# A change to a kernel

A Trainium2 kernel in raw Bass. Each change is traced through the code before it is run; then its result is given, and at the end why.

## The inputs

From the reference program:

~~~python
kernel_name = 'mk_seq_postln_d1_jaxref_r4_5cb9ad'
_drawn_inputs = setup_inputs
def setup_inputs(seed: int=0):
    np.random.seed(seed)
    _w = jnp.asarray
    def _L0_attn_setup():
        import jax, jax.numpy as jnp
        import numpy as np
        B, S, E, H = (2, 512, 256, 16)
        D = E // H
        key = jax.random.key(seed)
        ks = jax.random.split(key, 8)
        hidden_states = jax.random.normal(ks[0], (B, S, E), dtype=jnp.float32)
        Wq = jax.random.normal(ks[1], (E, E), dtype=jnp.float32) * 0.02
        Wk = jax.random.normal(ks[2], (E, E), dtype=jnp.float32) * 0.02
        Wv = jax.random.normal(ks[3], (E, E), dtype=jnp.float32) * 0.02
        bq = jnp.zeros((E,), jnp.float32)
        bk = jnp.zeros((E,), jnp.float32)
        bv = jnp.zeros((E,), jnp.float32)
        eye = jnp.eye(E, dtype=jnp.float32)
        Wfq = eye + jax.random.normal(ks[4], (E, E), dtype=jnp.float32) * 0.02
        Wfk = eye + jax.random.normal(ks[5], (E, E), dtype=jnp.float32) * 0.02
        bfq = jnp.zeros((E,), jnp.float32)
        bfk = jnp.zeros((E,), jnp.float32)
        return dict(hidden_states=hidden_states, Wq=Wq, bq=bq, Wk=Wk, bk=bk, Wv=Wv, bv=bv, Wfq=Wfq, bfq=bfq, Wfk=Wfk, bfk=bfk)
    _L0_attn_in = _L0_attn_setup()
    def _L0_ffn_setup():
        import jax, jax.numpy as jnp
        import numpy as np
        B, S, D, T = (4, 1024, 256, 8)
        key = jax.random.key(seed)
        k1, k2, k3, k4 = jax.random.split(key, 4)
        x = jax.random.normal(k1, (B, S, D), dtype=jnp.float32)
        tile_sigs = jax.random.normal(k2, (T, D), dtype=jnp.float32)
        bound = 1.0 / np.sqrt(D)
        W = jax.random.uniform(k3, (T, D, D), minval=-bound, maxval=bound, dtype=jnp.float32)
        b = jax.random.uniform(k4, (T, D), minval=-bound, maxval=bound, dtype=jnp.float32)
        return {'x': x, 'tile_sigs': tile_sigs, 'W': W, 'b': b}
    _L0_ffn_in = _L0_ffn_setup()
    _d = {'L0_attn_hidden_states': _L0_attn_in['hidden_states'], 'L0_attn_Wq': _L0_attn_in['Wq'], 'L0_attn_bq': _L0_attn_in['bq'], 'L0_attn_Wk': _L0_attn_in['Wk'], 'L0_attn_bk': _L0_attn_in['bk'], 'L0_attn_Wv': _L0_attn_in['Wv'], 'L0_attn_bv': _L0_attn_in['bv'], 'L0_attn_Wfq': _L0_attn_in['Wfq'], 'L0_attn_bfq': _L0_attn_in['bfq'], 'L0_attn_Wfk': _L0_attn_in['Wfk'], 'L0_attn_bfk': _L0_attn_in['bfk'], 'L0_ffn_tile_sigs': _L0_ffn_in['tile_sigs'], 'L0_ffn_W': _L0_ffn_in['W'], 'L0_ffn_b': _L0_ffn_in['b']}
    _x0 = _d['L0_attn_hidden_states']
    _d['L0_attn_hidden_states'] = jax.random.normal(jax.random.fold_in(jax.random.key(seed), 1), (4, 1024, 256), dtype=_x0.dtype)
    del _x0
    return _d
def setup_inputs(seed=0):
    import zlib
    import numpy as np
    out = dict(_drawn_inputs(seed))
    spreads = {'L0_attn_bq': (0.0, 0.8),
     'L0_attn_bk': (0.0, 0.723),
     'L0_attn_bv': (0.0, 0.1),
     'L0_attn_bfq': (0.0, 0.414),
     'L0_attn_bfk': (0.0, 0.8)}
    factors = {'L0_attn_Wq': 3.13, 'L0_attn_Wfq': 3.15}
    for name, (base, spread) in spreads.items():
        noise = np.random.default_rng([zlib.crc32(name.encode()), seed]).standard_normal(out[name].shape)
        drawn = base * np.exp(spread * noise) if base else spread * noise
        out[name] = jnp.asarray(drawn.astype(out[name].dtype))
    for name, factor in factors.items():
        out[name] = (out[name] * factor).astype(out[name].dtype)
    return out
~~~

## The kernel

This version passes the check below. Parts that the changes do not touch are left out, as marked.

~~~python
from contextlib import ExitStack
import concourse.bass as bass
from concourse import mybir
F32 = mybir.dt.float32
F32R = mybir.dt.float32r
F16 = mybir.dt.float16
I32 = mybir.dt.int32
ALU = mybir.AluOpType
ACT = mybir.ActivationFunctionType
AX = mybir.AxisListType.X
P = 128
HEADS = 16
EPS = 1e-5
BATCH = 8
CHUNK = 4
NT = 32
def front_slot(t):
    return 2 * t
def pair_slot(p):
    return 4 * p + 20
def ctx_slot(t):
    return pair_slot(t // 2) + (1 if t % 2 == 0 else 3)
def kv_slot(b):
    return front_slot(BATCH * b + BATCH - 1) + 5
def g_slot(t):
    b = t // BATCH
    return max(front_slot(t) + 3, kv_slot(b - 1) + 2 if b else 0)
GROUP_SIZES = [8, 4, 4, 4, 4, 4, 4]
GROUP_FIRST = [sum(GROUP_SIZES[:g]) for g in range(len(GROUP_SIZES))]
GROUP_MOST = max(GROUP_SIZES)
def group_slot(g):
    return pair_slot((GROUP_FIRST[g] + GROUP_SIZES[g]) // 2 - 1)
CUTS = [16, 24, 28, 32]
ROW_TILES = [8, 8, 4, 19]
PHASE_FIRST = [sum(ROW_TILES[:k]) for k in range(len(CUTS))]
WORD = 8
WORD_FIRST = [sum(-(-c // WORD) for c in ROW_TILES[:k]) for k in range(len(CUTS) + 1)]
EXPERT_TILES = 39
GROUP = 4
CUT_GROUP = [max(g for g in range(len(GROUP_SIZES)) if GROUP_FIRST[g] < c) for c in CUTS]
EARLY_SLOT = 72
PACED = 12
SLOTS = 150
def c_slot(n):
    return EARLY_SLOT + 2 * n if n < PACED else EARLY_SLOT + 2 * PACED + n - PACED
def group_of(n):
    return range(n - n % GROUP, min(n - n % GROUP + GROUP, EXPERT_TILES))
def ends_group(n):
    return n == group_of(n)[-1]
def group_cols(n):
    return slice(group_of(n)[0], group_of(n)[-1] + 1)
NORM_SLOTS = []
for _n in range(EXPERT_TILES):
    _slot = c_slot(group_of(_n)[-1]) + 6 + (_n % GROUP) * (2 if _n < PACED - GROUP else 1)
    NORM_SLOTS.append(max([_slot] + [other + 1 for other in NORM_SLOTS[-1:]]))
def norm_slot(n):
    return NORM_SLOTS[n]
def at(slot_of, count, lag=0):
    out = {}
    for i in range(count):
        out.setdefault(slot_of(i) + lag, []).append(i)
    return out
def build(nc, x, xT, Wq, Wk, WfqT, WfkT, WvT, bq, bk, bv, bfq, bfk, sigsT, W, b, out):
    N, E = x.shape
    X = W.shape[0]
    BATCHES = 4
    assert NT == N // P == BATCHES * BATCH and E == 2 * P
    assert EXPERT_TILES == (N + X * (P - 1)) // P == sum(ROW_TILES)
    for cut, first, count in zip(CUTS[:-1], PHASE_FIRST, ROW_TILES):
        assert first + count <= (cut * P - X * (P - P // P) + X - 1) // P
    HW = E // HEADS
    HH = HEADS // 2
    KVW = P + HH
    ROW = E + 8
    REGION = N + P
    FILL = X * REGION
    WORDS = WORD_FIRST[-1]
    MOST = 24
    PAIRS = NT // 2
    XT_RING, X_RING, E_RING, ET_RING, Y_RING, XS_RING = 4, 16, 4, 11, 8, 8
    rows = nc.dram_tensor("routed_rows", (FILL + P, ROW), F32, kind="Internal").ap()
    with ExitStack() as ctx:
        def sb(name, shape, dt=F32):
            return ctx.enter_context(nc.sbuf_tensor(name, shape, dt))
        def sem(name):
            return ctx.enter_context(nc.semaphore(name))
        def sems(name, n):
            return [sem(f"{name}{i}") for i in range(n)]
# ... lines 89 to 104 left out
        before = sb("before", [P, P], F16)
        ones = sb("ones", [P, P], F16)
        one_col = sb("one_col", [P, 1])
        ones_x = sb("ones_x", [P, X])
# ... lines 109 to 116 left out
        place_value = sb("place_value", [P, WORD])
        filler = sb("filler", [P, ROW])
        neg_s = sb("neg_s", [P, 3, 2, E])
        neg_max = sb("neg_max", [P, 3, 2])
# ... lines 121 to 133 left out
        y = sb("y", [P, Y_RING, E])
        stats = sb("stats", [P, NT, 6])
        mv = sb("mv", [P, NT, 2])
        lnv = sb("lnv", [P, NT])
        rstd = sb("rstd", [P, NT])
        nmr = sb("nmr", [P, NT])
        x1 = sb("x1", [P, NT, ROW])
        x1T = sb("x1T", [P, 2, 2, 2, P])
        best = sb("best", [P, GROUP_MOST])
# ... lines 143 to 145 left out
        at_row = sb("at_row", [P, GROUP_MOST, X])
        row_of = sb("row_of", [P, NT], I32)
        count_i = sb("count_i", [P, X], I32)
        tiles_i = sb("tiles_i", [P, X], I32)
# ... lines 150 to 158 left out
        off_f = sb("off_f", [P, MOST])
        exp_f = sb("exp_f", [P, MOST])
        packed = sb("packed", [P, MOST])
        packed_f = sb("packed_f", [P, MOST // WORD])
        row_tab = sb("row_tab", [P, EXPERT_TILES + WORD], I32)
        expert_tab = sb("expert_tab", [P, WORDS], I32)
        pad_tab = sb("pad_tab", [P, X], I32)
        xs = sb("xs", [P, XS_RING, ROW])
        xs_id = sb("xs_id", [P, EXPERT_TILES], I32)
        xsT = sb("xsT", [P, 4, 2, P])
        yc = sb("yc", [P, Y_RING, E])
        c_stats = sb("c_stats", [P, EXPERT_TILES, 6])
        c_mv = sb("c_mv", [P, EXPERT_TILES, 2])
        c_lnv = sb("c_lnv", [P, EXPERT_TILES])
        c_rstd = sb("c_rstd", [P, EXPERT_TILES])
        c_nmr = sb("c_nmr", [P, EXPERT_TILES])
        o_sb = sb("o_sb", [P, Y_RING, E])
        assert X ** WORD <= 1 << 24
        low = [ctx.enter_context(nc.psum_tensor(f"bank{i}", [P, 512], F32)) for i in range(3)]
        pair_banks = ctx.enter_context(nc.psum_tensor("pair_banks", [P, 2, 512], F32))
        high = [ctx.enter_context(nc.psum_tensor(f"bank{i}", [P, 512], F32)) for i in range(5, 8)]
        bank = low + [pair_banks[:, i, :] for i in range(2)] + high
        fold_ps, fold_row_ps = bank[2][:, :], bank[6][:, 0:E]
        proj_ps = [bank[i][:, :].rearrange("p (k e) -> p k e", k=2) for i in range(2)]
        eT_ps = bank[2][:, 0:E].rearrange("p (c t) -> p c t", c=2)
        ctx_pair = pair_banks[:, :, 0:2 * KVW].rearrange("p t (h e) -> p t h e", h=2)
        x1T_ps = bank[5][:, :].rearrange("p (t c n) -> p t c n", t=2, c=2)
        score_ps = bank[6][:, 0:GROUP_MOST * X].rearrange("p (t e) -> p t e", t=GROUP_MOST)
        rank_ps = bank[6][:, GROUP_MOST * X:2 * GROUP_MOST * X].rearrange("p (t e) -> p t e", t=GROUP_MOST)
        count_ps = bank[6][:, 2 * GROUP_MOST * X:2 * GROUP_MOST * X + X]
        gT_ps = bank[7][:, :].rearrange("p (c e) -> p c e", c=2)
        kv_ps = bank[7][:, 0:E].rearrange("p (h e) -> p h e", h=2)
        ksum_ps = bank[7][:, E:E + 2]
        def f_bank(n):
            return n % 2 if n < PHASE_FIRST[-1] else (0, 1, 3)[n % 3]
        def xsT_bank(n):
            return (2, 7)[n % 2] if n < PHASE_FIRST[-1] else (2, 7, 4)[n % 3]
        def last_in_bank(bank_of, n):
            same = [m for m in range(n) if bank_of(m) == bank_of(n)]
            return same[-1] if same else None
        def f_ps(n):
            return bank[f_bank(n)][:, 0:E]
        def xsT_ps(n):
            return bank[xsT_bank(n)][:, 0:E].rearrange("p (c t) -> p c t", c=2)
        wk_loaded, wq_loaded, wv_loaded = sem("wk_loaded"), sem("wq_loaded"), sem("wv_loaded")
        sigs_loaded, wx_loaded, fill_stored = sem("sigs_loaded"), sem("wx_loaded"), sem("fill_stored")
        ones_ready, consts, consts_v = sem("ones_ready"), sem("consts"), sem("consts_v")
        sign_step, sign_ready, prep, w_ready = sem("sign_step"), sem("sign_ready"), sem("prep"), sem("w_ready")
        b_widened, fold_ready, fold_high, fold_saved = sem("b_widened"), sem("fold_ready"), sem("fold_high"), sem("fold_saved")
        xT_loaded, x_loaded = sems("xT_loaded", 2), sems("x_loaded", X_RING // CHUNK)
        xTs_high, xTs_ready = sem("xTs_high"), sem("xTs_ready")
        proj_ready, neg_ready, exp_ready = sem("proj_ready"), sem("neg_ready"), sem("exp_ready")
        rz_ready, ekn_ready, g_done, esum_ready = sem("rz_ready"), sem("ekn_ready"), sem("g_done"), sem("esum_ready")
        gT_saved, kv_ready, ksum_ready = sem("gT_saved"), sem("kv_ready"), sem("ksum_ready")
        kv_biased, kvd_ready = sem("kv_biased"), sem("kvd_ready")
        eT_ready, eT_saved, ctx_ready = sem("eT_ready"), sem("eT_saved"), sem("ctx_ready")
        rden_ready, ctxn_ready, y_ready = sem("rden_ready"), sem("ctxn_ready"), sem("y_ready")
        stats_ready, mv_ready, lnv_ready = sem("stats_ready"), sem("mv_ready"), sem("lnv_ready")
        rstd_ready, nmr_ready, x1_ready = sem("rstd_ready"), sem("nmr_ready"), sem("x1_ready")
        x1T_ready, x1T_saved, scored = sem("x1T_ready"), sem("x1T_saved"), sem("scored")
        best_ready, is_best_ready, ranked_best = sem("best_ready"), sem("is_best_ready"), sem("ranked_best")
        first_ready, onehot_ready, rank_ready = sem("first_ready"), sem("onehot_ready"), sem("rank_ready")
# ... lines 221 to 223 left out
        row_tab_ready, expert_tab_ready = sem("row_tab_ready"), sem("expert_tab_ready")
        pads_ready, pads_stored = sem("pads_ready"), sem("pads_stored")
        xs_loaded, xs_id_saved = sems("xs_loaded", XS_RING), sem("xs_id_saved")
        xsT_ready, xsT_saved = sem("xsT_ready"), sem("xsT_saved")
# ... lines 228 to 230 left out
        CONSTS = 11 + WORD
        def halves(ap):
            return ap.rearrange("(c p) w -> p c w", c=2)
        def in_all(ap):
            return ap.rearrange("(o w) -> o w", o=1).to_broadcast([P, ap.shape[0]])
        def pair_of(p):
            return slice(2 * p, 2 * p + 2)
        def ring_pair(p, ring):
            return slice(2 * p % ring, 2 * p % ring + 2)
        def esums(t):
            return t // BATCH * (BATCH - 1) + max(t % BATCH, 1)
        def phase_of(cut_list, t):
            return min(k for k, cut in enumerate(cut_list) if t < cut)
        def expert_phase(n):
            return max(k for k, first_n in enumerate(PHASE_FIRST) if first_n <= n)
        def starts_word(n):
            return (n - PHASE_FIRST[expert_phase(n)]) % WORD == 0
        def load_experts(engine, n):
            k = expert_phase(n)
            engine.wait_ge(expert_tab_ready, k + 1)
            w = WORD_FIRST[k] + (n - PHASE_FIRST[k]) // WORD
            return engine.value_load(expert_tab[0:1, w:w + 1], min_val=0, max_val=X ** WORD - 1)
        def expert_columns(word, n):
            bits, i = X.bit_length() - 1, (n - PHASE_FIRST[expert_phase(n)]) % WORD
            return bass.ds(((word >> (bits * i)) & (X - 1)) * E, E)
        def projected(t):
            return t + 2 if t else 1
        splits = at(front_slot, NT, -3)
        fronts, ctxs = at(front_slot, NT), at(ctx_slot, NT)
        pairs = at(pair_slot, PAIRS)
        groups = at(group_slot, len(GROUP_SIZES))
        gs, kvs = at(g_slot, NT), at(kv_slot, BATCHES)
        tiles_c, norms_c = at(c_slot, EXPERT_TILES), at(norm_slot, EXPERT_TILES)
        cut_at = {group_slot(g): k for k, g in enumerate(CUT_GROUP)}
        def scatter_slot(t):
            g = max(g for g in range(len(GROUP_SIZES)) if GROUP_FIRST[g] <= t)
            return group_slot(g) + 15 + t - GROUP_FIRST[g]
        scatters = at(scatter_slot, NT)
        block = ctx.enter_context(nc.Block())
        @block.sync
        def _(sp):
            def load_xT(c):
                if c >= 2:
                    sp.wait_ge(xTs_ready, CHUNK * (c - 1))
                sp.dma_start(xT_sb[:, c % 2, :, :], halves(xT[:, c * CHUNK * P:(c + 1) * CHUNK * P])
                             ).then_inc(xT_loaded[c % 2], 16)
            def load_x(c):
                ring = X_RING // CHUNK
                if c >= ring:
                    sp.wait_ge(y_ready, CHUNK // 2 * (c - ring + 1))
                sp.dma_start(x_sb[:, c % ring * CHUNK:c % ring * CHUNK + CHUNK, :],
                             x[c * CHUNK * P:(c + 1) * CHUNK * P, :].rearrange("(t p) e -> p t e", p=P)
                             ).then_inc(x_loaded[c % ring], 16)
            sp.dma_start(w_raw[:, 0], halves(Wk)).then_inc(wk_loaded, 16)
            sp.dma_start(w_raw[:, 1], halves(WfkT)).then_inc(wk_loaded, 16)
            load_xT(0)
            sp.dma_start(w_raw[:, 2], halves(Wq)).then_inc(wq_loaded, 16)
            sp.dma_start(w_raw[:, 3], halves(WfqT)).then_inc(wq_loaded, 16)
            load_x(0)
            load_xT(1)
            load_x(1)
            sp.dma_start(sigs[:, :, :], halves(sigsT)).then_inc(sigs_loaded, 16)
            sp.dma_start(wvT_sb[:, :, :], halves(WvT)).then_inc(wv_loaded, 16)
            sp.dma_start(bv_row[:, :], in_all(bv)).then_inc(wv_loaded, 16)
            for c in range(2, NT // CHUNK):
                load_xT(c)
                load_x(c)
                if c == 3:
                    for h in range(2):
                        sp.dma_start(w_sb[:, h, :].rearrange("p (x e) -> p x e", x=X),
                                     W[:, h * P:(h + 1) * P, :].rearrange("x p e -> p x e")).then_inc(wx_loaded, 16)
                if c == 4:
                    sp.dma_start(bias_sb[:, :], in_all(b.rearrange("x e -> (x e)"))).then_inc(wx_loaded, 16)
            def first_rows(n, count):
                return nc.values_load_multi_w_load_instructions(
                    row_tab[0:1, n:n + count], engines=[mybir.EngineType.SP], min_val=0, max_val=FILL)[1]
            for k, (first_n, count) in enumerate(zip(PHASE_FIRST, ROW_TILES)):
                last = k == len(CUTS) - 1
                if last:
                    sp.wait_ge(pads_ready, 1)
                    for e in range(X):
                        end = sp.value_load(pad_tab[0:1, e:e + 1], min_val=0, max_val=FILL)
                        sp.dma_start(rows[bass.ds(end, P), :], filler[:, :]).then_inc(pads_stored, 16)
                sp.wait_ge(row_tab_ready, k + 1)
                for n in range(first_n, first_n + count):
                    if n % GROUP == 0:
                        start = first_rows(n, GROUP)
                    if n == first_n:
                        sp.wait_ge(rows_stored[k], 16 * (CUTS[k] - (CUTS[k - 1] if k else 0)))
                        if last:
                            sp.wait_ge(pads_stored, 16 * X)
                            sp.wait_ge(fill_stored, 16)
                    if n >= XS_RING and n % GROUP == 0:
                        sp.wait_ge(xs_id_saved, n // GROUP - XS_RING // GROUP + 1)
                    sp.dma_start(xs[:, n % XS_RING, :], rows[bass.ds(start[n % GROUP], P), :]
                                 ).then_inc(xs_loaded[n % XS_RING], 16)
            for slot in range(Y_RING):
                sp.wait_ge(out_stored[slot], 16 * len(range(slot, EXPERT_TILES, Y_RING)))
        @block.gpsimd
        def _(pool):
            pool.memset(ones[:, :], 1.0).then_inc(ones_ready, 1)
            pool.memset(ident[:, :], 0.0).then_inc(consts, 1)
            pool.memset(head_mask[:, :], 1.0).then_inc(consts, 1)
            pool.memset(before[:, :], 1.0).then_inc(consts, 1)
            pool.memset(eps[:, :], EPS).then_inc(consts, 1)
            pool.memset(one_col[:, :], 1.0).then_inc(consts, 1)
            pool.memset(ones_x[:, :], 1.0).then_inc(consts, 1)
            pool.memset(base[:, X:X + 1], float(FILL // P)).then_inc(consts, 1)
            for i in range(WORD):
                pool.memset(place_value[:, i:i + 1], float(X ** i)).then_inc(consts, 1)
            pool.iota(iota_j[:, :], pattern=[[1, MOST]], base=0, channel_multiplier=0).then_inc(consts, 1)
            pool.iota(iota_i[:, 0:X], pattern=[[-1, X]], base=X, channel_multiplier=0).then_inc(consts, 1)
            pool.iota(iota_i[:, X:2 * X], pattern=[[REGION // P, X]], base=0, channel_multiplier=0).then_inc(consts, 1)
            pool.memset(filler[:, :], 0.0).then_inc(consts, 1)
            pool.wait_ge(consts, CONSTS)
            pool.affine_select(out=ident[:, :], in_=ident[:, :], compare_op=ALU.not_equal, fill=1.0, base=0,
                               pattern=[[-1, P]], channel_multiplier=1).then_inc(consts_v, 1)
            pool.affine_select(out=before[:, :], in_=before[:, :], compare_op=ALU.is_ge, fill=0.0, base=-1,
                               pattern=[[1, P]], channel_multiplier=-1).then_inc(consts_v, 1)
            pool.affine_select(out=head_mask[:, :], in_=head_mask[:, :], compare_op=ALU.is_ge, fill=0.0, base=0,
                               pattern=[[-HW, HH]], channel_multiplier=1).then_inc(consts_v, 1)
            pool.iota(filler[:, E:E + 1].bitcast(I32), pattern=[[0, 1]], base=N,
                      channel_multiplier=0).then_inc(consts_v, 1)
            pool.memset(x1[:, :, E:ROW], 0.0).then_inc(consts_v, 1)
            pool.wait_ge(consts_v, 5)
            pool.affine_select(out=head_mask[:, :], in_=head_mask[:, :], compare_op=ALU.is_ge, fill=0.0,
                               base=HW - 1, pattern=[[HW, HH]], channel_multiplier=-1).then_inc(consts_v, 1)
            pool.iota(x1[:, :, E].bitcast(I32), pattern=[[P, NT]], base=0, channel_multiplier=1).then_inc(consts_v, 1)
            pool.dma_start(rows[FILL:FILL + P, :], filler[:, :]).then_inc(fill_stored, 16)
            last_row, last_token = pool.to_reg(FILL + P - 1), pool.to_reg(N - 1)
            pool.wait_ge(consts_v, 7)
            def expert_weights(c):
                pool.wait_ge(wx_loaded, 48)
                v = w_sb[:, c, :].rearrange("p (x e) -> p x e", x=X)[:, :, c * P:(c + 1) * P]
                pool.tensor_tensor(v, v, ident[:, None, :].to_broadcast([P, X, P]), ALU.add).then_inc(w_ready, 1)
            def sum_keys(t):
                b, k = divmod(t, BATCH)
                if k == 0:
                    return
# ... lines 370 to 378 left out
            def scatter_x1(t):
                g = max(g for g in range(len(GROUP_SIZES)) if GROUP_FIRST[g] <= t)
                pool.wait_ge(row_ready, g + 1)
                pool.wait_ge(x1_ready, t + 1)
                pool.indirect_dma_start(
                    out=rows, out_offset=bass.IndirectOffsetOnAxis(ap=row_of[:, t:t + 1], axis=0),
                    in_=x1[:, t, :], in_offset=None, bounds_check=last_row,
                    oob_is_err=False).then_inc(rows_stored[phase_of(CUTS, t)], 16)
            def scatter_out(n):
                pool.wait_ge(xs_id_saved, n // GROUP + 1)
                pool.wait_ge(f_normed, n + 1)
                pool.indirect_dma_start(
                    out=out, out_offset=bass.IndirectOffsetOnAxis(ap=xs_id[:, n:n + 1], axis=0),
                    in_=o_sb[:, n % Y_RING, :], in_offset=None, bounds_check=last_token,
                    oob_is_err=False).then_inc(out_stored[n % Y_RING], 16)
# ... lines 394 to 403 left out
        def _(act):
# ... lines 405 to 409 left out
            def save_eT(t):
                act.wait_ge(eT_ready, t + 1)
                if t >= ET_RING:
                    act.wait_ge(ctx_ready, t - ET_RING + 1)
                act.copy(eT_sb[:, t % ET_RING], eT_ps).then_inc(eT_saved, 1)
            def scale_keys(t):
                act.wait_ge(rz_ready, t + 1)
                if t >= E_RING:
                    act.wait_ge(g_done, t - E_RING + 1)
                    act.wait_ge(esum_ready, esums(t - E_RING))
                act.activation(ekn[:, t % E_RING, :], ek[:, t % 2, :], ACT.Copy,
                               scale=rz[:, t % 2:t % 2 + 1]).then_inc(ekn_ready, 1)
            def deviations(p):
                act.wait_ge(mv_ready, p + 1)
                act.activation(lnv[:, pair_of(p)], mv[:, pair_of(p), 1], ACT.Ln, bias=eps[:, 0:1]).then_inc(lnv_ready, 1)
                act.wait_ge(lnv_ready, p + 1)
                act.activation(rstd[:, pair_of(p)], lnv[:, pair_of(p)], ACT.Exp, scale=-0.5).then_inc(rstd_ready, 1)
            def save_x1T(p):
                act.wait_ge(x1T_ready, p + 1)
                if p >= 2:
                    act.wait_ge(scored, p - 1)
                act.copy(x1T[:, p % 2], x1T_ps).then_inc(x1T_saved, 1)
            def save_gT(b):
                act.wait_ge(g_done, BATCH * (b + 1))
                if b:
                    act.wait_ge(kv_ready, b)
                act.copy(gT_sb[:, :, :], gT_ps).then_inc(gT_saved, 1)
            def normalise(t):
                act.wait_ge(nmr_ready, t // 2 + 1)
                act.activation(x1[:, t, 0:E], y[:, t % Y_RING, :], ACT.Identity, scale=rstd[:, t:t + 1],
                               bias=nmr[:, t:t + 1]).then_inc(x1_ready, 1)
            def key_exponents(t):
                act.wait_ge(neg_ready, 2 * t + 1)
                act.activation(ek[:, t % 2, :], neg_s[:, t % 3, 0, :], ACT.Exp, scale=-1.0,
                               bias=neg_max[:, t % 3, 0:1], accum_out=zsum[:, t % 2:t % 2 + 1]).then_inc(exp_ready, 1)
            def query_exponents(t):
                act.wait_ge(neg_ready, 2 * t + 2)
                if t >= E_RING:
                    act.wait_ge(eT_ready, t - E_RING + 1)
                act.activation(eq[:, t % E_RING, :], neg_s[:, t % 3, 1, :], ACT.Exp, scale=-1.0,
                               bias=neg_max[:, t % 3, 1:2]).then_inc(exp_ready, 1)
            def save_xsT(n):
                act.wait_ge(xsT_ready, n + 1)
                if n >= 4:
                    act.wait_ge(f_ready, n - 3)
                act.copy(xsT[:, n % 4], xsT_ps(n)).then_inc(xsT_saved, 1)
                if ends_group(n):
                    first_n, last_n = group_of(n)[0], group_of(n)[-1]
                    act.copy(xs_id[:, group_cols(n)],
                             xs[:, first_n % XS_RING:last_n % XS_RING + 1, E].bitcast(I32)).then_inc(xs_id_saved, 1)
            def expert_deviations(n):
                cols = group_cols(n)
                act.wait_ge(f_mv, n // GROUP + 1)
                act.activation(c_lnv[:, cols], c_mv[:, cols, 1], ACT.Ln, bias=eps[:, 0:1]).then_inc(f_lnv, 1)
                act.wait_ge(f_lnv, n // GROUP + 1)
                act.activation(c_rstd[:, cols], c_lnv[:, cols], ACT.Exp, scale=-0.5).then_inc(f_rstd, 1)
            def normalise_expert(n):
                slot = n % Y_RING
                act.wait_ge(f_nmr, n // GROUP + 1)
                if n >= Y_RING:
                    act.wait_ge(out_stored[slot], 16 * (n // Y_RING))
                act.activation(o_sb[:, slot, :], yc[:, slot, :], ACT.Identity, scale=c_rstd[:, n:n + 1],
                               bias=c_nmr[:, n:n + 1]).then_inc(f_normed, 1)
# ... lines 473 to 498 left out
        def _(dve):
            def widen(i, loaded):
                dve.wait_ge(loaded, 64)
                dve.tensor_copy(b_wide[:, i], b_col[:, i, :, None].to_broadcast([P, 2, P])).then_inc(b_widened, 1)
            def save_fold(i, row):
                wc = wkq[:, :, :, i, :]
                fold = fold_ps.rearrange("p (c f) -> p c f", c=2)
                dve.wait_ge(fold_ready, 2 * i + 1)
                dve.tensor_copy(wc[:, 0], fold).then_inc(fold_high, 1)
                dve.wait_ge(fold_high, i + 1)
                dve.tensor_tensor(wc[:, 1], fold, wc[:, 0], ALU.subtract).then_inc(fold_saved, 1)
                dve.wait_ge(fold_ready, 2 * i + 2)
                dve.tensor_tensor(row[:, :], fold_row_ps, bf_row[:, i], ALU.add).then_inc(fold_saved, 1)
            def signs():
                dve.wait_ge(sigs_loaded, 16)
                dve.tensor_scalar(sign_neg[:, :, :], sigs[:, :, :], 0.0, None, ALU.is_lt).then_inc(sign_step, 1)
                dve.wait_ge(sign_step, 1)
                dve.scalar_tensor_tensor(out=sign[:, :, :].rearrange("p c x -> p (c x)"),
                                         in0=sigs[:, :, :].rearrange("p c x -> p (c x)"), scalar=0.0,
                                         in1=sign_neg[:, :, :].rearrange("p c x -> p (c x)"), op0=ALU.is_gt,
                                         op1=ALU.subtract).then_inc(sign_ready, 1)
            def tables_start():
                dve.tensor_copy(falling[:, :, :], iota_i[:, None, 0:X].to_broadcast([P, GROUP_MOST, X])).then_inc(prep, 1)
                dve.tensor_copy(onehot[:, 0, 0, :], iota_i[:, X:2 * X]).then_inc(prep, 1)
                dve.tensor_copy(taken[:, :], iota_i[:, X:2 * X]).then_inc(prep, 1)
                dve.tensor_copy(j_f[:, :], iota_j[:, :]).then_inc(prep, 1)
            def split(t):
                part = xT_sb[:, t // CHUNK % 2, :, t % CHUNK * P:(t % CHUNK + 1) * P]
                if t % CHUNK == 0:
                    dve.wait_ge(xT_loaded[t // CHUNK % 2], 16 * (t // CHUNK // 2 + 1))
                if t >= XT_RING:
                    dve.wait_ge(proj_ready, t - XT_RING + 2)
                dve.tensor_copy(xTs[:, t % XT_RING, 0], part).then_inc(xTs_high, 1)
                dve.wait_ge(xTs_high, t + 1)
                dve.tensor_tensor(xTs[:, t % XT_RING, 1], part, xTs[:, t % XT_RING, 0],
                                  ALU.subtract).then_inc(xTs_ready, 1)
            def maximum(t, i):
                dve.wait_ge(proj_ready, projected(t) + (1 if i and not t else 0))
                if t >= 3:
                    dve.wait_ge(exp_ready, 2 * (t - 3) + 2)
                dve.tensor_tensor_reduce(neg_s[:, t % 3, i, :], proj_ps[t % 2][:, i, :], (bk_row, bq_row)[i][:, :],
                                         -1.0, 3.0e38, ALU.add, ALU.min,
                                         neg_max[:, t % 3, i:i + 1]).then_inc(neg_ready, 1)
            def key_scale(t):
                dve.wait_ge(exp_ready, 2 * t + 1)
                if t >= 2:
                    dve.wait_ge(ekn_ready, t - 1)
                dve.reciprocal(rz[:, t % 2:t % 2 + 1], zsum[:, t % 2:t % 2 + 1]).then_inc(rz_ready, 1)
            def key_values(b):
                dve.wait_ge(kv_ready, b + 1)
                if b >= 2:
                    dve.wait_ge(ctx_ready, BATCH * (b - 1))
                if b == 0:
                    dve.wait_ge(wv_loaded, 32)
# ... lines 553 to 566 left out
            def denominators(p):
                dve.wait_ge(ctx_ready, 2 * p + 2)
                dve.reciprocal(rden[:, p % 2], ctx_pair[:, :, :, P:KVW]).then_inc(rden_ready, 1)
            def divide(p):
                dve.wait_ge(rden_ready, p + 1)
                dve.tensor_tensor(ctxn[:, p % 2].rearrange("p t (h w) -> p (t h) w", w=HW),
                                  ctx_pair[:, :, :, 0:P],
                                  rden[:, p % 2].rearrange("p t c h -> p (t c h)")[:, :, None]
                                  .to_broadcast([P, 2 * HEADS, HW]), ALU.mult).then_inc(ctxn_ready, 1)
            def add_tokens(p):
                dve.wait_ge(ctxn_ready, p + 1)
                if 2 * p >= Y_RING:
                    dve.wait_ge(x1_ready, 2 * p + 2 - Y_RING)
                dve.tensor_tensor(y[:, ring_pair(p, Y_RING), :], ctxn[:, p % 2], x_sb[:, ring_pair(p, X_RING), :],
                                  ALU.add).then_inc(y_ready, 1)
            def statistics(t):
                dve.wait_ge(y_ready, t // 2 + 1)
                dve.bn_stats(stats[:, t, :], y[:, t % Y_RING, :]).then_inc(stats_ready, 1)
            def moments(p):
                dve.wait_ge(stats_ready, 2 * p + 2)
                dve.bn_aggr(mv[:, 2 * p, :], stats[:, 2 * p, :])
                dve.bn_aggr(mv[:, 2 * p + 1, :], stats[:, 2 * p + 1, :]).then_inc(mv_ready, 1)
            def shifts(p):
                dve.wait_ge(rstd_ready, p + 1)
                dve.scalar_tensor_tensor(out=nmr[:, pair_of(p)], in0=mv[:, pair_of(p), 0], scalar=-1.0,
                                         in1=rstd[:, pair_of(p)], op0=ALU.mult, op1=ALU.mult).then_inc(nmr_ready, 1)
# ... lines 593 to 628 left out
            def step(instruction):
                table_steps[0] += 1
                instruction.then_inc(table_step, 1)
            def stepped():
                dve.wait_ge(table_step, table_steps[0])
            def tables(k):
                J, first_n, last = ROW_TILES[k], PHASE_FIRST[k], k == len(CUTS) - 1
                words = -(-J // WORD)
                whole = words * WORD
                dve.wait_ge(count_ready, k + 1)
                if last:
                    dve.tensor_copy(pad_tab[:, :], count_ps).then_inc(pads_ready, 1)
                step(dve.tensor_scalar(count_i[:, :], count_ps, float(P - 1 if last else 0), None, ALU.add))
                yield
# ... lines 643 to 656 left out
                step(dve.tensor_tensor(base[:, 0:X], tiles_f[:, :], tile_end[:, :], ALU.subtract))
                step(dve.tensor_tensor(past[:, 0:whole, :], j_f[:, 0:whole, None].to_broadcast([P, whole, X]),
                                       tile_end[:, None, :].to_broadcast([P, whole, X]), ALU.is_ge))
                yield
                stepped()
# ... lines 662 to 664 left out
                step(dve.tensor_tensor(skipped[:, 0:whole, :], past[:, 0:whole, :],
                                       skip[:, None, :].to_broadcast([P, whole, X]), ALU.mult))
                yield
                stepped()
# ... lines 669 to 674 left out
                stepped()
                dve.tensor_scalar(row_tab[:, first_n:first_n + whole], off_f[:, 0:whole], float(P), float(FILL),
                                  ALU.mult, ALU.min).then_inc(row_tab_ready, 1)
                step(dve.tensor_reduce(exp_f[:, 0:whole], past[:, 0:whole, :], AX, ALU.add))
                yield
                stepped()
                step(dve.scalar_tensor_tensor(out=packed[:, 0:whole].rearrange("p (k i) -> p k i", i=WORD),
                                              in0=exp_f[:, 0:whole].rearrange("p (k i) -> p k i", i=WORD),
                                              scalar=float(X - 1),
                                              in1=place_value[:, None, :].to_broadcast([P, words, WORD]),
                                              op0=ALU.min, op1=ALU.mult))
                yield
# ... lines 687 to 703 left out
            def add_bias(n, word):
                dve.wait_ge(f_ready, n + 1)
                if n >= Y_RING:
                    dve.wait_ge(f_normed, n - Y_RING + 1)
                dve.tensor_tensor(yc[:, n % Y_RING, :], f_ps(n), bias_sb[:, expert_columns(word, n)],
                                  ALU.add).then_inc(f_biased, 1)
            def expert_shifts(n):
                cols = group_cols(n)
                dve.wait_ge(f_rstd, n // GROUP + 1)
                dve.scalar_tensor_tensor(out=c_nmr[:, cols], in0=c_mv[:, cols, 0], scalar=-1.0,
                                         in1=c_rstd[:, cols], op0=ALU.mult, op1=ALU.mult).then_inc(f_nmr, 1)
            def expert_statistics(n):
                dve.wait_ge(f_biased, n + 1)
                dve.bn_stats(c_stats[:, n, :], yc[:, n % Y_RING, :]).then_inc(f_stats, 1)
            def expert_moments(n):
                for i in group_of(n):
                    dve.wait_ge(f_stats, i + 1)
                    last = dve.bn_aggr(c_mv[:, i, :], c_stats[:, i, :])
                last.then_inc(f_mv, 1)
# ... lines 723 to 731 left out
            dve.wait_ge(fold_saved, 4)
            routing, table, word = iter(()), iter(()), None
            for S in range(SLOTS):
                for g in groups.get(S - 12, ()):
# ... lines 736 to 738 left out
                if S - 16 in cut_at:
                    table = tables(cut_at[S - 16])
                for t in fronts.get(S - 1, ()):
                    key_scale(t)
# ... lines 743 to 749 left out
                next(routing, None)
                next(table, None)
                for t in splits.get(S, ()):
                    if t >= 2:
# ... lines 754 to 759 left out
                for p in pairs.get(S - 6, ()):
                    statistics(2 * p)
                    statistics(2 * p + 1)
                next(table, None)
                next(routing, None)
                for t in fronts.get(S, ()):
# ... lines 766 to 769 left out
                for p in pairs.get(S - 6, ()):
                    moments(p)
                next(table, None)
                if S == 1:
                    signs()
                    tables_start()
                if S - 16 == group_slot(CUT_GROUP[-1]):
                    for _ in table:
                        pass
                for n in tiles_c.get(S - 3, ()):
                    if starts_word(n):
                        word = load_experts(dve, n)
                    add_bias(n, word)
                for n in tiles_c.get(S - 4, ()):
                    expert_statistics(n)
                    if ends_group(n):
                        expert_moments(n)
                for n in tiles_c.get(S - 5, ()):
                    if ends_group(n):
                        expert_shifts(n)
        @block.tensor
        def _(pe):
            def fold(i, loaded):
                pe.wait_ge(loaded, 64)
                for c in range(2):
                    for m in range(2):
                        last = pe.matmul(fold_ps[:, c * E:(c + 1) * E], w_raw[:, 2 * i, m, c * P:(c + 1) * P],
                                         w_raw[:, 2 * i + 1, m, :], start=(m == 0), stop=(m == 1))
                last.then_inc(fold_ready, 1)
                pe.wait_ge(b_widened, i + 1)
                for m in range(2):
                    last = pe.matmul(fold_row_ps, b_wide[:, i, m, :], w_raw[:, 2 * i + 1, m, :],
                                     start=(m == 0), stop=(m == 1))
                last.then_inc(fold_ready, 1)
            def keep_warm(count):
                for _ in range(count):
                    pe.matmul(bank[2][:, :], ones[:, :], ones[:, None, :].to_broadcast([P, 4, P]),
                              start=True, stop=True)
            def project(t, part):
                pe.wait_ge(xTs_ready, t + 1)
                if t >= 2:
                    pe.wait_ge(neg_ready, 2 * (t - 2) + 2)
                for xi, wi in ((0, 0), (0, 1), (1, 0)):
                    for c in range(2):
                        last = pe.matmul(proj_ps[t % 2][:, part, :], xTs[:, t % XT_RING, xi, c, :],
                                         wkq[:, wi, c, part, :], start=(xi + wi + c == 0), stop=((xi, c) == (1, 1)))
                last.then_inc(proj_ready, 1)
            def key_products(t):
                b, k = divmod(t, BATCH)
                if t % CHUNK == 0:
                    ring = X_RING // CHUNK
                    pe.wait_ge(x_loaded[t // CHUNK % ring], 16 * (t // CHUNK // ring + 1))
                if k == 0 and b:
                    pe.wait_ge(gT_saved, b)
                    pe.wait_ge(kv_biased, 2 * b)
                pe.wait_ge(ekn_ready, t + 1)
                for c in range(2):
                    last = pe.matmul(gT_ps[:, c, :], x_sb[:, t % X_RING, c * P:(c + 1) * P], ekn[:, t % E_RING, :],
                                     start=(k == 0 and c == 0), stop=(k == BATCH - 1), skip_group_check=True)
                last.then_inc(g_done, 1)
            def key_values(b):
                pe.wait_ge(gT_saved, b + 1)
                if b == 0:
                    pe.wait_ge(wv_loaded, 32)
                for h in range(2):
                    for c in range(2):
                        pe.matmul(kv_ps[:, h, :], gT_sb[:, c, h * P:(h + 1) * P], wvT_sb[:, c, h * P:(h + 1) * P],
                                  start=(c == 0), stop=(c == 1))
                pe.wait_ge(esum_ready, (b + 1) * (BATCH - 1))
                for h in range(2):
                    last = pe.matmul(ksum_ps[:, h:h + 1], esum[:, b % 2, h * P:(h + 1) * P], one_col[:, :],
                                     start=True, stop=True)
                last.then_inc(kv_ready, 1)
            def query_transposes(t):
                pe.wait_ge(exp_ready, 2 * t + 2)
                if t:
                    pe.wait_ge(eT_saved, t)
                for c in range(2):
                    last = pe.transpose(eT_ps[:, c, :], eq[:, t % E_RING, c * P:(c + 1) * P], ident[:, :])
                last.then_inc(eT_ready, 1)
            def contexts(t):
                pe.wait_ge(eT_saved, t + 1)
                if t >= 2:
                    pe.wait_ge(ctxn_ready, t // 2)
                if t % BATCH == 0:
                    pe.wait_ge(kvd_ready, 3 * (t // BATCH + 1))
                for h in range(2):
                    last = pe.matmul(ctx_pair[:, t % 2, h, :], eT_sb[:, t % ET_RING, h, :],
                                     kvd[:, t // BATCH % 2, h, :], start=True, stop=True)
                last.then_inc(ctx_ready, 1)
            def token_transposes(p):
                pe.wait_ge(x1_ready, 2 * p + 2)
                if p:
                    pe.wait_ge(x1T_saved, p)
                for t in range(2):
                    for c in range(2):
                        last = pe.transpose(x1T_ps[:, t, c, :], x1[:, 2 * p + t, c * P:(c + 1) * P], ident[:, :])
                last.then_inc(x1T_ready, 1)
            def scores(p):
                g = max(g for g in range(len(GROUP_SIZES)) if GROUP_FIRST[g] <= 2 * p)
                pe.wait_ge(x1T_saved, p + 1)
                if p == 0:
                    pe.wait_ge(sign_ready, 1)
                if g:
                    pe.wait_ge(at_row_ready, g)
                counted = len([k for k in range(len(CUTS)) if group_slot(CUT_GROUP[k]) + 15 < pair_slot(p) + 11])
                if counted:
                    pe.wait_ge(count_read, counted)
# ... lines 878 to 882 left out
            def ranks(g):
# ... lines 884 to 891 left out
                for i in range(size - 1):
                    pe.matmul(rank_ps[:, i + 1:size, :], ones[:, :],
                              hot[:, 1 + i:2 + i, :].to_broadcast([P, size - 1 - i, X]), start=False, stop=False)
                pe.matmul(rank_ps[:, 0:size, :], ones[:, :], hot[:, 0:1, :].to_broadcast([P, size, X]),
                          start=False, stop=True).then_inc(rank_ready, 1)
            def counts(k):
                g = CUT_GROUP[k]
                pe.wait_ge(carry_ready, g + 1)
                pe.wait_ge(at_row_ready, g + 1)
                pe.matmul(count_ps, ones[:, :], onehot[:, 1 - g % 2, 0, :], start=True, stop=True
                          ).then_inc(count_ready, 1)
            def expert_transposes(n):
                pe.wait_ge(xs_loaded[n % XS_RING], 16 * (n // XS_RING + 1))
                m = last_in_bank(xsT_bank, n)
                if m is not None:
                    pe.wait_ge(xsT_saved, m + 1)
                elif xsT_bank(n) == 7:
                    pe.wait_ge(kv_biased, 2 * BATCHES)
                elif xsT_bank(n) == 2:
                    pe.wait_ge(eT_saved, NT)
                else:
                    pe.wait_ge(ctxn_ready, PAIRS)
                for c in range(2):
                    last = pe.transpose(xsT_ps(n)[:, c, :], xs[:, n % XS_RING, c * P:(c + 1) * P], ident[:, :])
                last.then_inc(xsT_ready, 1)
            def expert_products(n, word):
                pe.wait_ge(xsT_saved, n + 1)
                m = last_in_bank(f_bank, n)
                if m is not None:
                    pe.wait_ge(f_biased, m + 1)
                elif f_bank(n) < 2:
                    pe.wait_ge(neg_ready, 2 * NT)
                else:
                    pe.wait_ge(ctxn_ready, PAIRS)
                for c in range(2):
                    last = pe.matmul(f_ps(n), xsT[:, n % 4, c, :], w_sb[:, c, expert_columns(word, n)],
                                     start=(c == 0), stop=(c == 1))
                last.then_inc(f_ready, 1)
            pe.wait_ge(ones_ready, 1)
            keep_warm(9)
            fold(0, wk_loaded)
            pe.wait_ge(fold_saved, 1)
            project(0, 0)
            pe.wait_ge(fold_saved, 2)
            fold(1, wq_loaded)
            pe.wait_ge(fold_saved, 4)
            pe.wait_ge(neg_ready, 1)
            project(0, 1)
            pe.wait_ge(consts_v, 7)
            word = None
            for S in range(SLOTS):
                for t in fronts.get(S, ()):
                    if t:
                        project(t, slice(0, 2))
                for t in gs.get(S, ()):
                    key_products(t)
                for t in fronts.get(S - 3, ()):
                    query_transposes(t)
                for t in ctxs.get(S, ()):
                    contexts(t)
                for p in pairs.get(S - 9, ()):
                    token_transposes(p)
                for p in pairs.get(S - 11, ()):
                    scores(p)
                for b in kvs.get(S, ()):
                    key_values(b)
                for g in groups.get(S - 13, ()):
                    ranks(g)
                if S - 15 in cut_at:
                    counts(cut_at[S - 15])
                for n in tiles_c.get(S, ()):
                    if n == 0:
                        pe.wait_ge(w_ready, 2)
                    expert_transposes(n)
                for n in tiles_c.get(S - 2, ()):
                    if starts_word(n):
                        word = load_experts(pe, n)
                    expert_products(n, word)
def kernel(**inputs):
    import numpy as np
    import concourse.bacc as bacc
    from concourse.bass_utils import run_bass_kernel_spmd
    a = {k.split("_", 2)[2]: np.asarray(v) for k, v in inputs.items()}
    B, S, E = a["hidden_states"].shape
    flat = a["hidden_states"].reshape(B * S, E)
    laid = {
        "x": flat, "xT": flat.T,
        "Wq": a["Wq"], "Wk": a["Wk"],
        "WfqT": a["Wfq"].T, "WfkT": a["Wfk"].T,
        "WvT": a["Wv"].T,
        "bq": a["bq"].reshape(2, P).T, "bk": a["bk"].reshape(2, P).T, "bv": a["bv"], "bfq": a["bfq"], "bfk": a["bfk"],
        "sigsT": a["tile_sigs"].T, "W": a["W"], "b": a["b"],
    }
    laid = {k: np.ascontiguousarray(v) for k, v in laid.items()}
    nc = bacc.Bacc("TRN2", target_bir_lowering=False, num_devices=1)
    aps = {k: nc.dram_tensor(f"in_{k}", v.shape, mybir.dt.from_np(v.dtype), kind="ExternalInput").ap()
           for k, v in laid.items()}
    out = nc.dram_tensor("out", (B * S, E), F32, kind="ExternalOutput").ap()
    build(nc, out=out, **aps)
    r = run_bass_kernel_spmd(nc, [{f"in_{k}": v for k, v in laid.items()}], core_ids=[0])
    return r.results[0]["out"].reshape(B, S, E)
~~~

## The check

Each version is built for the chip and then run in the instruction-level simulator with its race detector on. The run must end, and the outputs must be finite and agree with the reference within bounds. A version can fail by a data race, a semaphore race, a deadlock, NaN or inf, wrong values, a read of memory that it has not written, or a refusal by the build. The simulator fills memory that was never written with NaN and refuses most reads of bytes that still belong to an earlier tile.

## Change 1, to the kernel above

~~~diff
--- before.py
+++ after.py
@@ -301,20 +301,20 @@
                                      W[:, h * P:(h + 1) * P, :].rearrange("x p e -> p x e")).then_inc(wx_loaded, 16)
                 if c == 4:
                     sp.dma_start(bias_sb[:, :], in_all(b.rearrange("x e -> (x e)"))).then_inc(wx_loaded, 16)
-            def first_rows(n, count):
+            def loaded_rows(table, i, count):
                 return nc.values_load_multi_w_load_instructions(
-                    row_tab[0:1, n:n + count], engines=[mybir.EngineType.SP], min_val=0, max_val=FILL)[1]
+                    table[0:1, i:i + count], engines=[mybir.EngineType.SP], min_val=0, max_val=FILL)[1]
             for k, (first_n, count) in enumerate(zip(PHASE_FIRST, ROW_TILES)):
                 last = k == len(CUTS) - 1
                 if last:
                     sp.wait_ge(pads_ready, 1)
-                    for e in range(X):
-                        end = sp.value_load(pad_tab[0:1, e:e + 1], min_val=0, max_val=FILL)
-                        sp.dma_start(rows[bass.ds(end, P), :], filler[:, :]).then_inc(pads_stored, 16)
+                    for e in range(0, X, GROUP):
+                        for end in loaded_rows(pad_tab, e, GROUP):
+                            sp.dma_start(rows[bass.ds(end, P), :], filler[:, :]).then_inc(pads_stored, 16)
                 sp.wait_ge(row_tab_ready, k + 1)
                 for n in range(first_n, first_n + count):
                     if n % GROUP == 0:
-                        start = first_rows(n, GROUP)
+                        start = loaded_rows(row_tab, n, GROUP)
                     if n == first_n:
                         sp.wait_ge(rows_stored[k], 16 * (CUTS[k] - (CUTS[k - 1] if k else 0)))
                         if last:
@@ -801,9 +801,9 @@
                     last = pe.matmul(fold_row_ps, b_wide[:, i, m, :], w_raw[:, 2 * i + 1, m, :],
                                      start=(m == 0), stop=(m == 1))
                 last.then_inc(fold_ready, 1)
-            def keep_warm(count):
+            def keep_warm(count, into):
                 for _ in range(count):
-                    pe.matmul(bank[2][:, :], ones[:, :], ones[:, None, :].to_broadcast([P, 4, P]),
+                    pe.matmul(into, ones[:, :], ones[:, None, :].to_broadcast([P, into.shape[1] // P, P]),
                               start=True, stop=True)
             def project(t, part):
                 pe.wait_ge(xTs_ready, t + 1)
@@ -928,7 +928,7 @@
                                      start=(c == 0), stop=(c == 1))
                 last.then_inc(f_ready, 1)
             pe.wait_ge(ones_ready, 1)
-            keep_warm(9)
+            keep_warm(9, bank[2][:, :])
             fold(0, wk_loaded)
             pe.wait_ge(fold_saved, 1)
             project(0, 0)
@@ -948,6 +948,9 @@
                 for t in fronts.get(S - 3, ()):
                     query_transposes(t)
                 for t in ctxs.get(S, ()):
+                    if t == NT - BATCH:
+                        pe.wait_ge(eT_saved, NT)
+                        keep_warm(8, bank[2][:, :])
                     contexts(t)
                 for p in pairs.get(S - 9, ()):
                     token_transposes(p)
@@ -962,8 +965,13 @@
                 for n in tiles_c.get(S, ()):
                     if n == 0:
                         pe.wait_ge(w_ready, 2)
+                    if n == PHASE_FIRST[-1]:
+                        keep_warm(7, bank[5][:, :])
                     expert_transposes(n)
                 for n in tiles_c.get(S - 2, ()):
+                    if S - 16 == group_slot(CUT_GROUP[-1]):
+                        pe.wait_ge(x1T_saved, PAIRS)
+                        keep_warm(5, bank[5][:, :])
                     if starts_word(n):
                         word = load_experts(pe, n)
                     expert_products(n, word)
~~~

### Trace

**Step 1. The diff, in order.**
- SP helper: `first_rows(n, count)` becomes `loaded_rows(table, i, count)`, with the same multi-load and the same bounds 0..FILL.
- SP pads: eight single `value_load`s of `pad_tab` become two loads of four. Touches `pad_tab`, `rows`, `filler`, `pads_stored`.
- SP tiles: `start = loaded_rows(row_tab, n, GROUP)`.
- PE `keep_warm(count, into)`: destination and broadcast width now come from `into`.
- PE start: nine warm matmuls into bank 2.
- PE contexts: at t == 24, a wait `eT_saved >= 32`, then eight matmuls into bank 2.
- PE expert transposes: at n == 20, seven matmuls into bank 5, with no new wait.
- PE expert products: at one slot, a wait `x1T_saved >= 16`, then five matmuls into bank 5.

**Step 2. Pad loads.** `tile_sigs` and W have T = 8, so X = 8. `range(0, 8, 4)` gives e = 0 and 4, reading columns 0:4 and 4:8 of `pad_tab` [P, 8]. Nothing runs past the end. The `[1]` of the result was already indexed as `start[n % GROUP]` with four entries, so iterating it yields four ends. Eight DMAs add 8*16 = 128, which equals `16 * X` in `sp.wait_ge(pads_stored, 16 * X)`. The bytes come from `dve.tensor_copy(pad_tab[:, :], count_ps).then_inc(pads_ready, 1)`, and `sp.wait_ge(pads_ready, 1)` stands before both loads. The single copy writes all eight columns, so the wider read is covered.

**Step 3. Do the four loaded values get mixed?** Each is used as `bass.ds(end, P)` right after the load of its four. The second load comes after the first four DMAs on the same sequencer and produces its own values. The previous `start` (n = 16..19) has been consumed by then, and n = 20 reloads because 20 % 4 == 0. The regions are REGION = N + P rows apart, and the order over e stays 0..7, so each pad goes to the same rows as before. `filler` and its id column are written by pool before `consts_v`; this hunk changes neither the source nor the `pads_ready` gate. Count_ps is produced ahead of that gate, and the SP point of first use does not move ahead of it.

**Step 4. Row loads.** For n = 0, 8, 16 and 20 the call is `row_tab[0:1, n:n+4]`, and the last is n = 36, columns 36:40 of a table 39 + 8 = 47 wide. The expression is identical to the old one.

**Step 5. keep_warm shapes.** `bank[2][:, :]` and `bank[5][:, :]` are [P, 512] fp32. `bank` is low 0..2, pair 3 and 4, high 5..7, so index 5 is a whole PSUM tensor. 512 // 128 = 4, so the moving operand is [P, 4, P] fp16 and the output is 512 columns, one 2 KiB bank. The Trainium skill's PSUM page allows one matmul one bank. `ones` is written by `pool.memset(ones...)`, and `pe.wait_ge(ones_ready, 1)` precedes every call. The first call is the old one.

**Step 6. Bank 2 at t = 24: is ACT still reading it?** `ctx_slot(24)` = pair_slot(12) + 1 = 69. Bank 2 holds `eT_ps`; its reader is `act.copy(eT_sb..., eT_ps).then_inc(eT_saved, 1)`. The last query transpose is t = 31 at slot 62 + 3 = 65, already issued. The wait for 32 needs all 32 copies complete, so no read of bank 2 remains. The fold reads finished long before, by `fold_saved` 4.

**Step 7. Can that wait hang?** `save_eT(31)` needs eT_ready 32 (slot 65) and ctx_ready >= 31 - 11 + 1 = 21, given by contexts(20) at slot 61. eT_ready 32 needs exp_ready 64, which comes from project(31) at slot 62. Could ACT hold something ahead of that copy which needs contexts(24)? The ACT schedule is left out. The printed PE lines still bound it: `query_transposes(t)` waits `eT_saved >= t`, so save_eT(23) must be reachable with PE stopped at slot 51 (t = 24). One batch of eight tiles, 16 slots, later, save_eT(31) is reachable by slot 67 under the regular schedule, before 69. ACT items printed agree: save_gT(3) needs g_done 32, with g_slot(31) = 65; deviations(10) needs contexts(21) at slot 63. On DVE, key_values(3) needs ctx_ready 16. None needs slot 69.

**Step 8. Bank 2 afterwards.** The next writer is expert_transposes(0), `c_slot(0)` = 72, xsT_bank 2, on PE after the warm matmuls. The skill's TensorE page says MATMULs start and complete in program order, so the transpose lands last. ACT reads only after `xsT_ready`, incremented by that later transpose. The 128 x 256 region read is fully rewritten.

**Step 9. Bank 5 at the products.** group_slot(6) = pair_slot(15) = 80, so S = 96 and `tiles_c.get(94)`: c_slot(11) = 72 + 22 = 94, hence n = 11. It fires once. Bank 5 is `x1T_ps`; the last token transposes are p = 15 at slot 89. The reader is `act.copy(x1T[:, p % 2], x1T_ps)`, and x1T_saved >= 16 means all of them are complete. It cannot hang newly: `scores(15)` at slot 91 already waits `x1T_saved, p + 1` = 16.

**Step 10. Bank 5 at n = 20, with no wait: is it guarded?** c_slot(20) = 72 + 24 + 8 = 104. PE has passed slot 91 and slot 96, both of which waited for 16 on its own queue. No ACT read of bank 5 can be outstanding. Later users: f_bank gives 0, 1, 3 and xsT_bank 2, 7, 4, never 5. Scores, ranks and counts use bank 6.

**Step 11. Accumulation groups and counters.** A start matmul clears written bits of its own bank only. At slot 69 bank 2 has no open group, and at 96 and 104 bank 5 has none; gT's long group sits in bank 7. The warm matmuls increment nothing, so `ctx_ready`, `xsT_ready` and `f_ready` counts hold. `eT_saved` and `x1T_saved` are each raised by one engine, and the new waits name their final totals. In products, `word` is loaded after the warm calls; n = 11 does not start a word, so the older value stays valid.

**Step 12. Weighing.** No fault emerges. The riskiest new access is the bank 5 burst at n = 20, which carries no wait; `pe.wait_ge(x1T_saved, p + 1)` in scores(15) closes it. The bank 2 burst is closed by its own `eT_saved >= NT`, with a small residue in the unseen ACT order. The forecast is that the version passes.

Verdict before the run: it passes the check (chance of passing: 93 in 100).

### Result

The version passed the check. It also gave the right result on a Trainium2 chip.

## Why change 1 passed

A near version failed with a data race:

~~~text
PsumBankConflict: PSUM bank conflict (core 0): DVE READ(bank6) and the earlier PE WRITE(bank6) both use PSUM bank 6, partitions 0-31, and nothing orders them: the earlier instruction is PE instruction #535 and engine DVE is only synchronized with PE instructions through #519.
Prior Instruction I-4483 :  PE Matmult out=[dt.float32@bank6_set+256:[[512, 128], [1, 256]]] in=[dt.float16@ones_set:[[128, 128], [0, 2], [1, 128]], dt.float16@ones_set:[[128, 128], [1, 128]]] start_tensor_calc=True stop_tensor_calc=True tile_size=(128, 128) tile_position=(0, 0) 
[cut]
~~~

From that version to this one:

~~~diff
--- before.py
+++ after.py
@@ -187,5 +187,4 @@
         rank_ps = bank[6][:, GROUP_MOST * X:2 * GROUP_MOST * X].rearrange("p (t e) -> p t e", t=GROUP_MOST)
         count_ps = bank[6][:, 2 * GROUP_MOST * X:2 * GROUP_MOST * X + X]
-        spare_ps = bank[6][:, 256:512]
         gT_ps = bank[7][:, :].rearrange("p (c e) -> p c e", c=2)
         kv_ps = bank[7][:, 0:E].rearrange("p (h e) -> p h e", h=2)
@@ -951,5 +950,6 @@
                 for t in ctxs.get(S, ()):
                     if t == NT - BATCH:
-                        keep_warm(16, spare_ps)
+                        pe.wait_ge(eT_saved, NT)
+                        keep_warm(8, bank[2][:, :])
                     contexts(t)
                 for p in pairs.get(S - 9, ()):
@@ -967,9 +967,10 @@
                         pe.wait_ge(w_ready, 2)
                     if n == PHASE_FIRST[-1]:
-                        keep_warm(16, spare_ps)
+                        keep_warm(7, bank[5][:, :])
                     expert_transposes(n)
                 for n in tiles_c.get(S - 2, ()):
                     if S - 16 == group_slot(CUT_GROUP[-1]):
-                        keep_warm(12, spare_ps)
+                        pe.wait_ge(x1T_saved, PAIRS)
+                        keep_warm(5, bank[5][:, :])
                     if starts_word(n):
                         word = load_experts(pe, n)
~~~

The riskiest places are the three new bursts, since a matmul writes a whole bank while ACT or DVE may still read it.
- At t = 24, slot 69, `pe.wait_ge(eT_saved, NT)` makes all 32 ACT copies out of bank 2 complete first.
- At n = 11, slot 96, `pe.wait_ge(x1T_saved, PAIRS)` covers bank 5. scores(15) at slot 91 had already waited for 16. That same order protects the burst at n = 20, slot 104. No later expert tile uses bank 5.

The near version wrote `spare_ps`, `bank[6][:, 256:512]`, with no wait added. Scores, ranks and counts share bank 6, and DVE reads it. The message names a Matmult from `ones` into bank 6 at +256, 256 columns wide, as PE instruction #535, while DVE is synchronized only through #519. The part shown does not say which DVE read or which burst it was; the first burst, at slot 69, is likely.

The deciding rule is in the message and agrees with the Trainium skill's PSUM page: two engines on one bank and quadrant need an order, even at disjoint columns. On the chip this version gave the right result; the near version was not run there.

The trace in hindsight. The forecast was right. Steps 6, 9 and 10 decided it: every reader of banks 2 and 5 is finished before each burst. The recount agrees: contexts(24) at slot 69, query_transposes(31) at 65, token_transposes(15) at 89, scores(15) at 91, and the later bursts at 96 and 104. Step 7 rested partly on the left-out ACT schedule: nothing printed shows where `save_eT(31)` stands in ACT's order. The pass settles that the new wait for 32 at slot 69 does not deadlock. The chip run gave the right result as well.

To carry over. When warm-up matmuls are added to a PE stream, check the whole PSUM bank they write, not just their columns. For each burst, find the wait that shows every earlier ACT or DVE read of that bank complete.
